# A change to a kernel

A Trainium2 kernel in raw Bass. Each change is traced through the code before it is run; then its result is given, and at the end why.

## The inputs

From the reference program:

~~~python
kernel_name = 'mk_seq_preln_d1_jaxref_r8_93ebb0'
_drawn_inputs = setup_inputs
def setup_inputs(seed: int=0):
    np.random.seed(seed)
    _w = jnp.asarray
    def _L0_attn_setup():
        import jax, jax.numpy as jnp
        import numpy as np
        from jax import lax
        N_EMBD = 128
        N_HEAD = 16
        HEAD_DIM = N_EMBD // N_HEAD
        EPS = 1e-06
        B, T = (4, 256)
        def _feature_map(x):
            return jax.nn.elu(x) + 1.0
        key = jax.random.key(seed)
        ks = jax.random.split(key, 5)
        scale = 1.0 / np.sqrt(N_EMBD)
        return {'x': jax.random.normal(ks[0], (B, T, N_EMBD), jnp.float32), 'W_attn': jax.random.normal(ks[1], (N_EMBD, 3 * N_EMBD), jnp.float32) * scale, 'b_attn': jax.random.normal(ks[2], (3 * N_EMBD,), jnp.float32) * 0.01, 'W_proj': jax.random.normal(ks[3], (N_EMBD, N_EMBD), jnp.float32) * scale, 'b_proj': jax.random.normal(ks[4], (N_EMBD,), jnp.float32) * 0.01}
    _L0_attn_in = _L0_attn_setup()
    def _L0_ffn_setup():
        import jax, jax.numpy as jnp
        import numpy as np
        B, S, D = (4, 256, 128)
        EXP = 4
        H = EXP * D
        E = 8
        TOP_K = 2
        key = jax.random.key(seed)
        ks = jax.random.split(key, 8)
        scale1 = 1.0 / np.sqrt(D)
        scale2 = 1.0 / np.sqrt(H)
        x = jax.random.normal(ks[0], (B, S, D), dtype=jnp.float32)
        W1 = jax.random.uniform(ks[1], (E, D, H), jnp.float32, -scale1, scale1)
        b1 = jax.random.uniform(ks[2], (E, H), jnp.float32, -scale1, scale1)
        W2 = jax.random.uniform(ks[3], (E, H, D), jnp.float32, -scale2, scale2)
        b2 = jax.random.uniform(ks[4], (E, D), jnp.float32, -scale2, scale2)
        Wr = jax.random.uniform(ks[5], (D, E), jnp.float32, -scale1, scale1)
        br = jax.random.uniform(ks[6], (E,), jnp.float32, -scale1, scale1)
        return {'input_emb': x, 'W1': W1, 'b1': b1, 'W2': W2, 'b2': b2, 'Wr': Wr, 'br': br}
    _L0_ffn_in = _L0_ffn_setup()
    _d = {'L0_attn_x': _L0_attn_in['x'], 'L0_attn_W_attn': _L0_attn_in['W_attn'], 'L0_attn_b_attn': _L0_attn_in['b_attn'], 'L0_attn_W_proj': _L0_attn_in['W_proj'], 'L0_attn_b_proj': _L0_attn_in['b_proj'], 'L0_ffn_W1': _L0_ffn_in['W1'], 'L0_ffn_b1': _L0_ffn_in['b1'], 'L0_ffn_W2': _L0_ffn_in['W2'], 'L0_ffn_b2': _L0_ffn_in['b2'], 'L0_ffn_Wr': _L0_ffn_in['Wr'], 'L0_ffn_br': _L0_ffn_in['br']}
    _x0 = _d['L0_attn_x']
    _d['L0_attn_x'] = jax.random.normal(jax.random.fold_in(jax.random.key(seed), 1), (16, 256, 128), dtype=_x0.dtype)
    del _x0
    return _d
def setup_inputs(seed=0):
    import zlib
    import numpy as np
    out = dict(_drawn_inputs(seed))
    spreads = {}
    factors = {'L0_attn_b_attn': 3.594, 'L0_attn_b_proj': 3.761, 'L0_ffn_b1': 3.826, 'L0_ffn_b2': 3.225}
    for name, (base, spread) in spreads.items():
        noise = np.random.default_rng([zlib.crc32(name.encode()), seed]).standard_normal(out[name].shape)
        drawn = base * np.exp(spread * noise) if base else spread * noise
        out[name] = jnp.asarray(drawn.astype(out[name].dtype))
    for name, factor in factors.items():
        out[name] = (out[name] * factor).astype(out[name].dtype)
    return out
~~~

## The kernel

This version passes the check below. Parts that the changes do not touch are left out, as marked.

~~~python
from contextlib import ExitStack
import concourse.bass as bass
from concourse import mybir
F32 = mybir.dt.float32
F16 = mybir.dt.float16
BF16 = mybir.dt.bfloat16
I32 = mybir.dt.int32
ALU = mybir.AluOpType
ACT = mybir.ActivationFunctionType
AX = mybir.AxisListType
def block_kernel(nc, x_d, wqkv_d, bqkv_d, wproj_d, bproj_d, w1_d, b1_d, w2_d, b2_d, wr_d, br_d, out_d):
    P = 128
    SEQS, T, D = x_d.shape
    NT = SEQS * T // P
    U = SEQS
    TPU = T // P
    H, DH = 16, D // 16
    E, _, HID = w1_d.shape
    HC = HID // P
    DV = DH + 1
    KV = DV * DH
    LN_EPS, DEN_EPS = 1e-5, 1e-6
    LOADS = 4
# ... lines 24 to 37 stand in the diff
        def sem(name):
            return ctx.enter_context(nc.semaphore(name))
        ps = ctx.enter_context(nc.psum_tensor("ps", [P, 8, 512], F32))
        x = sb("x", [P, NT, D])
        wqkv = sb("wqkv", [P, 3 * D])
        bqkv = sb("bqkv", [P, 3 * D])
        wproj = sb("wproj", [P, D])
# ... lines 45 to 47 left out
        w1h = sb("w1h", [P, E, HID], F16)
        w1l = sb("w1l", [P, E, HID], F16)
        w2h = sb("w2h", [P, E, HC, D], F16)
        w2l = sb("w2l", [P, E, HC, D], F16)
# ... lines 52 to 54 left out
        b1s = sb("b1s", [P, E * HC])
        b2p = sb("b2p", [3, E, D], BF16)
        ones3 = sb("ones3", [3, P], BF16)
        ident = sb("ident", [P, P])
# ... lines 59 to 62 left out
        iota = sb("iota", [P, E])
# ... lines 64 to 66 left out
        xn_s = sb("xn_s", [P, 2, TPU, D])
        xT_s = sb("xT_s", [P, 2, T])
        work = sb("work", [P, 2 * H * KV])
        qk = sb("qk", [P, NT, 2 * D])
        vaug = sb("vaug", [P, NT, H, DV])
        kv_s = sb("kv_s", [P, 2, TPU, H, KV])
# ... lines 73 to 102 stand in the diff
        stats_done = sem("stats_done")
        rstd_done = sem("rstd_done")
# ... lines 105 to 123 left out
        x2_done = sem("x2_done")
        var2_done = sem("var2_done")
# ... lines 126 to 138 stand in the diff
        wmax_done = sem("wmax_done")
        wall_done = sem("wall_done")
        scale_done = sem("scale_done")
        whi_done = sem("whi_done")
# ... lines 143 to 156 stand in the diff
                    body(it * 2 + par, par)
        def tiles(t, u):
            return t[:, bass.ds(u * TPU, TPU)]
        @block.sync
        def _(sp):
            for g in range(LOADS):
                sp.dma_start(x[:, g * TPL:(g + 1) * TPL, :], xv[:, g * TPL:(g + 1) * TPL, :]).then_inc(x_in[g], 16)
            sp.dma_start(wf[:, 0, :].rearrange("p (e h) -> p e h", e=E), w1_d.rearrange("e d h -> d e h")).then_inc(w1_in, 16)
            sp.dma_start(wf[:, 1, :].rearrange("p (e c d) -> p e c d", e=E, c=HC),
                         w2_d.rearrange("e (c p) d -> p e c d", p=P)).then_inc(w2_in, 16)
            sp.wait_ge(pfx_done, NT + 2 * TPU)
            sp.dma_start(b2r, b2_d.rearrange("e d -> (e d)").unsqueeze(0)).then_inc(small_in[6], 16)
# ... lines 169 to 178 stand in the diff
            nc.gpsimd.memset(ones[:], 1.0).then_inc(pchain, 1)
            nc.gpsimd.memset(ones3[:], 1.0).then_inc(const_done, 1)
            nc.gpsimd.memset(neghalf[:], -0.5).then_inc(const_done, 1)
            nc.gpsimd.memset(vaug[:, :, :, DH:DV], 1.0).then_inc(const_done, 1)
            nc.gpsimd.iota(iota_i[:], [[1, E]], base=0, channel_multiplier=0).then_inc(pchain, 1)
            pool.wait_ge(pchain, 3)
            nc.gpsimd.affine_select(out=ident[:], in_=ident[:], compare_op=ALU.not_equal, fill=1.0, base=0,
                                    pattern=[[-1, P]], channel_multiplier=1).then_inc(const_done, 1)
# ... lines 187 to 192 stand in the diff
            def kv_products(u, par):
                pool.wait_ge(phi_done, u + 3)
                pool.wait_ge(pfx_done, u * 2 + 2)
                for a in range(TPU):
                    k = qk[:, bass.ds(u * TPU + a, 1), D:2 * D].rearrange("p a (h i) -> p (a h) i", i=DH)
                    v = vaug[:, bass.ds(u * TPU + a, 1), :, :].rearrange("p a h j -> p (a h) j")
                    nc.gpsimd.tensor_tensor(kv_s[:, par, a].rearrange("p h (j i) -> p h j i", j=DV),
                                            k.unsqueeze(2).broadcast_to([P, H, DV, DH]),
                                            v.unsqueeze(3).broadcast_to([P, H, DV, DH]), ALU.mult).then_inc(kv_done, 1)
            units(pool, kv_products, 0, U // 2)
            pool.wait_ge(wmax_done, 3)
            nc.gpsimd.partition_all_reduce(sc[:, 4:7], sc[:, 0:3], P, bass.bass_isa.ReduceOp.max).then_inc(wall_done, 1)
            units(pool, kv_products, U // 2, U)
            pool.wait_ge(small_in[1], 16)
            for g in range(LOADS):
                xg = x[:, g * TPL:(g + 1) * TPL, :]
# ... lines 209 to 214 stand in the diff
            act.dma_start(bqkv[:, :], bqkv_d.partition_broadcast(P)).then_inc(small_in[0], 16)
            act.dma_start(bproj[:, :], bproj_d.partition_broadcast(P)).then_inc(small_in[1], 16)
# ... lines 217 to 221 left out
            nc.scalar.activation(b1T[:, :], ps[:, 6, 0:E * HC], ACT.Copy).then_inc(b1T_out, 1)
# ... lines 223 to 245 left out
            nc.scalar.activation(b1s[:], b1T[:], ACT.Abs).then_inc(wabs_done, 1)
            act.wait_ge(scale_done, 1)
            nc.scalar.activation(w1h[:].rearrange("p e h -> p (e h)"), wf[:, 0], ACT.Copy, scale=sc[:, 12:13]).then_inc(whi_done, 1)
            nc.scalar.activation(w2h[:].rearrange("p e c d -> p (e c d)"), wf[:, 1], ACT.Copy, scale=sc[:, 13:14]).then_inc(whi_done, 1)
            nc.scalar.activation(b1s[:], b1T[:], ACT.Copy, scale=sc[:, 17:18]).then_inc(achain, 1)
            def copy_yT(u, par):
                act.wait_ge(yT_done, u + 1)
                act.wait_ge(proj_done, u + 1)
# ... lines 254 to 281 stand in the diff
            def link(ins):
                count["chain"] += 1
# ... lines 284 to 291 stand in the diff
                with dve.Fori(0, TPL // 4) as i:
                    for j in range(4):
                        t = i * 4 + (j + g * TPL)
                        nc.vector.bn_stats(st[:, bass.ds(t, 1), :].rearrange("p a s -> p (a s)"),
                                           x[:, bass.ds(t, 1), :].rearrange("p a d -> p (a d)")).then_inc(bn_done, 1)
            dve.wait_ge(bn_done, NT)
# ... lines 298 to 311 left out
            def norm(u, par, which, done):
                for a in range(TPU):
                    t = u * TPU + a
                    ins = nc.vector.tensor_scalar(xn_s[:, par, a], x[:, bass.ds(t, 1), :].rearrange("p a d -> p (a d)"),
# ... lines 316 to 350 left out
            def attend(u, par):
                for a in range(TPU):
# ... lines 353 to 356 left out
                    for g, (h0, h1) in enumerate(HEADS):
                        n = h1 - h0
                        ins = nc.vector.tensor_tensor(
# ... lines 360 to 363 left out
                for a in range(TPU):
                    t = u * TPU + a
                    dve.wait_ge(m_done, t + 3)
                    nc.vector.tensor_reduce(nd[:, bass.ds(t, 1), :].rearrange("p a n -> p (a n)"),
                                            m_s[:, a].rearrange("p (n i) -> p n i", i=DH), AX.X, ALU.add).then_inc(red_done, 1)
            dve.wait_ge(phi_done, U + 2)
            units(dve, attend, 0, U)
            dve.wait_ge(wall_done, 1)
            i32 = lambda a, b: sc[:, a:b].bitcast(I32)
# ... lines 373 to 387 stand in the diff
            ndv = nd[:, :, :].rearrange("p t (h j) -> p t h j", j=DV)
            link(nc.vector.tensor_scalar(rd[:, :, :], ndv[:, :, :, DH], DEN_EPS, None, ALU.add))
            link(nc.vector.reciprocal(rd[:, :, :], rd[:, :, :]))
            dve.wait_ge(xb_done, LOADS)
            def quotient(u, par):
                nc.vector.tensor_tensor(xn_s[:, par].rearrange("p a (h j) -> p a h j", j=DH),
# ... lines 394 to 423 left out
            nc.vector.tensor_tensor(b2hml[:, 2], b2f, b2hml[:, 1], ALU.subtract).then_inc(b2_done, 1)
            dve.wait_ge(b2_done, 1)
            dve.wait_ge(rstd_done, 2)
            norm(0, 0, 1, norm2_done)
            norm(1, 1, 1, norm2_done)
            dve.wait_ge(small_in[4], 16)
# ... lines 430 to 440 stand in the diff
                for par in range(2):
                    u = it * 2 + par
                    dve.wait_ge(lg_done, u + 3)
                    nc.vector.tensor_tensor(tiles(lg, u), ps[:, 6 + par, 0:TPU * E].rearrange("p (a e) -> p a e", a=TPU),
                                            br[:, :].unsqueeze(1).broadcast_to([P, TPU, E]), ALU.add).then_inc(lgs_done, 1)
            with dve.Fori(0, U // 2 - 1) as it:
# ... lines 447 to 449 left out
            over_e = lambda a: a.unsqueeze(2).broadcast_to([P, NT, E])
# ... lines 451 to 462 left out
            link(nc.vector.scalar_tensor_tensor(out=r8[:, 2], in0=r8[:, 1], scalar=-3.4e38, in1=r8[:, 2],
                                                op0=ALU.mult, op1=ALU.add))
            top(r8[:, 2], r1[:, 1, :], r1[:, 6, :], r8[:, 0], r8[:, 3])
            nc.vector.tensor_tensor(r1[:, 3, :], r1[:, 1, :], r1[:, 0, :], ALU.subtract).then_inc(gap_done, 1)
            dve.wait_ge(gexp_done, 1)
            link(nc.vector.tensor_scalar(r1[:, 2, :], r1[:, 4, :], 1.0, None, ALU.add))
# ... lines 469 to 503 stand in the diff
            pe.wait_ge(small_in[5], 16)
            nc.tensor.transpose(ps[:, 6, 0:E * HC], b1r[:, :], ident[0:E * HC, 0:E * HC]).then_inc(b1T_done, 1)
            def turn(bank, par, done):
                for a in range(TPU):
                    ins = nc.tensor.transpose(ps[:, bank, a * P:(a + 1) * P], xn_s[:, par, a], ident[:, :])
                ins.then_inc(done, 1)
# ... lines 510 to 515 left out
            def qkv(it, last):
                for par in range(2):
# ... lines 518 to 520 left out
                    for a in range(TPU):
                        ins = nc.tensor.matmul(ps[:, 2 + 2 * par + a, 0:3 * D], xT_s[:, par, a * P:(a + 1) * P], wqkv[:, :],
# ... lines 523 to 531 left out
            def prefix(u, par):
                for a in range(TPU):
                    pe.wait_ge(kv_done, u * TPU + (a + 1))
                    pe.wait_ge(m_done, u * TPU + (a + 1))
                    for g, (h0, h1) in enumerate(HEADS):
# ... lines 537 to 540 left out
                        ins = nc.tensor.matmul(o, tri[:, :], kv[a], start=(a == 0), stop=True)
# ... lines 542 to 549 left out
            def proj(it, last):
                for par in range(2):
# ... lines 552 to 554 left out
                    for a in range(TPU):
                        ins = nc.tensor.matmul(ps[:, 2 + par, a * P:(a + 1) * P], xT_s[:, par, a * P:(a + 1) * P], wproj[:, :],
# ... lines 557 to 570 left out
            def router(it, last):
                for par in range(2):
                    u = it * 2 + par
                    pe.wait_ge(x2T_out, u + 1)
                    pe.wait_ge(lgs_done, u + 1)
                    for a in range(TPU):
                        ins = nc.tensor.matmul(ps[:, 6 + par, a * E:(a + 1) * E], xT_s[:, par, a * P:(a + 1) * P], wr[:, :],
                                               start=True, stop=True)
# ... lines 579 to 619 stand in the diff
    import numpy as _np
    import concourse.bacc as _bacc
# ... lines 622 to 633 left out
~~~

## The check

Each version is built for the chip and then run in the instruction-level simulator with its race detector on. The run must end, and the outputs must be finite and agree with the reference within bounds. A version can fail by a data race, a semaphore race, a deadlock, NaN or inf, wrong values, a read of memory that it has not written, or a refusal by the build. The simulator fills memory that was never written with NaN and refuses most reads of bytes that still belong to an earlier tile.

## Change 1, to the kernel above

~~~diff
--- before.py
+++ after.py
@@ -24,14 +24,29 @@
     TPL = NT // LOADS
     assert TPU == 2 and D == P and U % 2 == 0
     HEADS = [(0, 6), (6, 11), (11, 16)]
-    X_SCALE = 2.0 ** 11
+    X_SCALE = 2.0 ** 4
     W_TOP = 2.0 ** 9
     H_TOP = 2.0 ** 14
-    TOK = 512
-    NB = NT * P // TOK
-    SUB = TOK // P
+    TOP = 2
+    RT = [18, NT - 18]
+    R = len(RT)
+    T0 = [sum(RT[:r]) for r in range(R)]
+    RB = [TOP * n + E - 1 for n in RT]
+    B0 = [sum(RB[:r]) for r in range(R)]
+    NBLK = sum(RB)
+    BODY = 6
+    ITERS = NBLK // BODY
+    MIX_FROM = RB[0] // BODY
+    MIX = RT[0] // (ITERS - MIX_FROM)
+    TAIL = 7
+    DEPTH = 3
+    MID = NT * P // 2
+    assert NBLK % BODY == 0 and MIX * (ITERS - MIX_FROM) == RT[0] and RT[1] % TAIL == 0
     xv = x_d.rearrange("s (a p) d -> p (s a) d", p=P)
     ov = out_d.rearrange("s (a p) d -> p (s a) d", p=P)
+    x2_rows = nc.dram_tensor("x2_rows", [NT * P, D], F32).ap()
+    y_rows = nc.dram_tensor("y_rows", [NBLK * P, D], F32).ap()
+    x2v = x2_rows.rearrange("(t p) c -> p t c", p=P)
     with ExitStack() as ctx:
         def sb(name, shape, dt=F32):
             return ctx.enter_context(nc.sbuf_tensor(name, shape, dt))
@@ -73,30 +88,75 @@
         nd = sb("nd", [P, NT, H * DV])
         rd = sb("rd", [P, NT, H])
         lg = sb("lg", [P, NT, E])
-        r8 = sb("r8", [P, 5, NT, E])
+        r8 = sb("r8", [P, 4, NT, E])
         r1 = sb("r1", [P, 8, NT])
-        routed = sb("routed", [P, NT, E])
+        ident_h = sb("ident_h", [P, P], F16)
+        ones_h = sb("ones_h", [P, P], F16)
+        before_h = sb("before_h", [P, P], F16)
+        count_i = sb("count_i", [P, P], I32)
+        slot_of = sb("slot_of", [P, P], F16)
+        block_of = sb("block_of", [P, NBLK], F16)
+        block_f = sb("block_f", [P, NBLK])
+        full_at = sb("full_at", [P, max(RT)])
+        token_of = sb("token_of", [P, NT], F16)
+        in_round = sb("in_round", [P, E, NT])
+        in_row = sb("in_row", [P, R, E])
         b2hml = sb("b2hml", [1, 3, E * D], BF16)
         sc = sb("sc", [P, 24])
         ndf = nd[:, :, :].rearrange("p t n -> p (t n)")
-        xTh = ndf[:, 0:NT * P // 2].bitcast(F16)
-        xTl = ndf[:, NT * P // 2:NT * P].bitcast(F16)
         kvf = kv_s[:, :, :, :, :].rearrange("p b a h n -> p (b a h n)")
         b2r, b2s, b2f = (kvf[0:1, n * E * D:(n + 1) * E * D] for n in range(3))
         te = work[:, 0:4 * T * 2].rearrange("p (w a t d) -> p w a t d", w=2, a=2, t=TPU)
         t_s, e_s = te[:, 0], te[:, 1]
         m_s = work[:, :].rearrange("p (a n) -> p a n", a=2)
-        h32 = qk[:, 0:16, :].rearrange("p (b c n) d -> p b c (n d)", b=2, c=HC)
-        hh = vaug[:, 0:15, :, :].rearrange("p t h d -> p (t h d)")[:, 0:2048].bitcast(F16).rearrange(
-            "p (b c n) -> p b c n", b=2, c=HC)
-        hl = vaug[:, 15:31, :, :].rearrange("p t h d -> p (t h d)")[:, 0:2048].bitcast(F16).rearrange(
-            "p (b c n) -> p b c n", b=2, c=HC)
+        def places(region):
+            at = [0]
+            def place(n, dt=F32):
+                words = n if dt in (F32, I32) else n // 2
+                at[0] += words
+                assert at[0] <= region.shape[1]
+                v = region[:, at[0] - words:at[0]]
+                return v if dt == F32 else v.bitcast(dt)
+            return place
+        in_qk = places(qk[:, :, :].rearrange("p t d -> p (t d)"))
+        x2_words = in_qk(2 * TPU * D)
+        x2row = x2_words.bitcast(F16).rearrange("p (b a c) -> p b a c", b=2, a=TPU)
+        slot_hot = in_qk(TOP * NT * P, F16).rearrange("p (c t s) -> p c t s", c=TOP, t=NT)
+        HB = RB[0] + 1
+        block_hot = in_qk(TOP * NT * HB, F16).rearrange("p (c t n) -> p c t n", c=TOP, t=NT)
+        block_eq = in_qk(TOP * NT * HB, F16).rearrange("p (c t n) -> p c t n", c=TOP, t=NT)
+        in_nd = places(ndf)
+        xg_words = in_nd(BODY * D)
+        xg = xg_words.bitcast(F16).rearrange("p (b c) -> p b c", b=BODY)
+        xgT = in_nd(DEPTH * 2 * P, F16).rearrange("p (b c) -> p b c", b=DEPTH)
+        pre = in_nd(DEPTH * HC * P).rearrange("p (b c n) -> p b c n", b=DEPTH, c=HC)
+        hh = in_nd(DEPTH * HC * P, F16).rearrange("p (b c n) -> p b c n", b=DEPTH, c=HC)
+        hl = in_nd(DEPTH * HC * P, F16).rearrange("p (b c n) -> p b c n", b=DEPTH, c=HC)
+        in_v = places(vaug[:, :, :, :].rearrange("p t h d -> p (t h d)"))
+        ysb = in_v(DEPTH * D).rearrange("p (b d) -> p b d", b=DEPTH)
+        yg = in_v(TAIL * TOP * D).rearrange("p (b c d) -> p b c d", b=TAIL, c=TOP)
+        ids = in_v(NBLK, I32)
+        ix = in_v(BODY, I32)
+        ixy = in_v(TAIL * TOP, I32).rearrange("p (b c) -> p b c", b=TAIL)
+        expert_i = in_v(NBLK, I32)
+        pos_i = in_v(NT * TOP, I32).rearrange("p (t c) -> p t c", c=TOP)
+        part_i = in_v(2 * NT * TOP, I32).rearrange("p (w t c) -> p w t c", w=2, c=TOP)
+        part_h = in_v(2 * NT * TOP, F16).rearrange("p (w t c) -> p w t c", w=2, c=TOP)
+        pos_f = in_v(NT * TOP).rearrange("p (t c) -> p t c", c=TOP)
+        picked = in_v(NT * E, F16).rearrange("p (t e) -> p t e", e=E)
+        tot, upto, ahead = (in_v(E * NT).rearrange("p (e t) -> p e t", e=E) for _ in range(3))
+        pos8 = in_v(NT * E).rearrange("p (t e) -> p t e", e=E)
+        cnt, nblk, ends, base = (in_v(R * E).rearrange("p (r e) -> p r e", r=R) for _ in range(4))
+        full = in_v(R * E * max(RT)).rearrange("p (r e j) -> p r e j", r=R, e=E)
+        slot_past = in_qk(RB[0] * E)
+        expert_f = in_qk(NBLK)
         x_in = [sem(f"x_in{g}") for g in range(LOADS)]
         wq_in = sem("wq_in")
         w1_in = sem("w1_in")
         w2_in = sem("w2_in")
         small_in = [sem(f"small_in{g}") for g in range(7)]
         const_done = sem("const_done")
+        table_done = sem("table_done")
         chain = sem("chain")
         pchain = sem("pchain")
         achain = sem("achain")
@@ -126,13 +186,10 @@
         norm2_done = sem("norm2_done")
         x2T_done = sem("x2T_done")
         x2T_out = sem("x2T_out")
-        xh_done = sem("xh_done")
-        xl_done = sem("xl_done")
         lg_done = sem("lg_done")
         lgs_done = sem("lgs_done")
         gap_done = sem("gap_done")
         gexp_done = sem("gexp_done")
-        routed_done = sem("routed_done")
         b1T_done = sem("b1T_done")
         b1T_out = sem("b1T_out")
         wabs_done = sem("wabs_done")
@@ -143,14 +200,37 @@
         wlo_done = sem("wlo_done")
         b2_done = sem("b2_done")
         b2_in = sem("b2_in")
+        out_done = sem("out_done")
+        xh_done = sem("xh_done")
+        xl_done = sem("xl_done")
+        x2_stored = [sem(f"x2_stored{b}") for b in range(2)]
+        picked_done = sem("picked_done")
+        count_done = sem("count_done")
+        part_done = sem("part_done")
+        slot_hot_done = sem("slot_hot_done")
+        block_eq_done = sem("block_eq_done")
+        block_hot_done = sem("block_hot_done")
+        inverse_done = sem("inverse_done")
+        ids_done = sem("ids_done")
+        expert_done = sem("expert_done")
+        ix_done = sem("ix_done")
+        ixy_done = sem("ixy_done")
+        gathered = [sem(f"gathered{b}") for b in range(BODY)]
+        turn_done = sem("turn_done")
+        turn_out = sem("turn_out")
         up_done = sem("up_done")
-        relu1_done = sem("relu1_done")
+        pre_done = sem("pre_done")
         hi_done = sem("hi_done")
         lo_done = sem("lo_done")
         down_done = sem("down_done")
-        acc_done = sem("acc_done")
-        out_done = sem("out_done")
+        y_out = sem("y_out")
+        y_stored = [sem(f"y_stored{b}") for b in range(DEPTH)]
+        y_gathered = [sem(f"y_gathered{b}") for b in range(TAIL)]
+        mix_half = sem("mix_half")
+        mix_done = sem("mix_done")
         block = ctx.enter_context(nc.Block())
+        def stored_before(n, b):
+            return len(range(b, n, DEPTH))
         def units(eng, body, first, end):
             with eng.Fori(first // 2, end // 2) as it:
                 for par in range(2):
@@ -169,10 +249,27 @@
             sp.wait_ge(b2_done, 1)
             for r in range(3):
                 sp.dma_start(b2p[r:r + 1, :, :].rearrange("p e d -> p (e d)"), b2hml[0:1, r, :]).then_inc(b2_in, 16)
-            for b in range(NB):
-                sp.wait_ge(acc_done, (b + 1) * E * SUB + 2 * SUB)
-                sp.dma_start(ov[:, b * SUB:(b + 1) * SUB, :], x[:, b * SUB:(b + 1) * SUB, :]).then_inc(out_done, 16)
-            sp.wait_ge(out_done, 16 * NB)
+            def store_x2(u, par):
+                sp.wait_ge(xl_done, u + 1)
+                sp.dma_start(x2v[:, bass.ds(u * TPU, TPU), :], x2_words.rearrange("p (b a d) -> p b a d", b=2, a=TPU)[:, par]).then_inc(x2_stored[par], 16)
+            units(sp, store_x2, 0, U)
+            def store_y(n, j):
+                sp.wait_ge(y_out, n + 3)
+                sp.dma_start(y_rows[bass.ds(n * P, P), :], ysb[:, j % DEPTH]).then_inc(y_stored[j % DEPTH], 16)
+            def store_out(t, n):
+                sp.wait_ge(mix_done, t + (n + TAIL))
+                sp.dma_start(ov[:, bass.ds(t, n), :], x[:, bass.ds(t, n), :]).then_inc(out_done, 16)
+            with sp.Fori(0, MIX_FROM) as it:
+                for j in range(BODY):
+                    store_y(it * BODY + j, j)
+            with sp.Fori(MIX_FROM, ITERS) as it:
+                for j in range(BODY):
+                    store_y(it * BODY + j, j)
+                store_out(it * MIX + (-MIX_FROM * MIX), MIX)
+            with sp.Fori(0, RT[1] // TAIL) as it:
+                for s in range(TAIL):
+                    store_out(it * TAIL + (T0[1] + s), 1)
+            sp.wait_ge(out_done, 16 * (ITERS - MIX_FROM + RT[1]))
         @block.gpsimd
         def _(pool):
             nc.gpsimd.memset(ident[:], 0.0).then_inc(pchain, 1)
@@ -187,6 +284,26 @@
             nc.gpsimd.affine_select(out=tri[:], in_=ones[:], compare_op=ALU.is_ge, fill=0.0, base=0,
                                     pattern=[[1, P]], channel_multiplier=-1).then_inc(const_done, 1)
             nc.gpsimd.tensor_copy(iota[:], iota_i[:]).then_inc(const_done, 1)
+            nc.gpsimd.memset(ones_h[:], 1.0).then_inc(table_done, 1)
+            nc.gpsimd.memset(in_round[:], 1.0).then_inc(table_done, 1)
+            nc.gpsimd.memset(in_row[:], 1.0).then_inc(table_done, 1)
+            nc.gpsimd.iota(count_i[:], [[1, P]], base=0, channel_multiplier=0).then_inc(table_done, 1)
+            pool.wait_ge(const_done, 6)
+            pool.wait_ge(table_done, 4)
+            nc.gpsimd.tensor_copy(ident_h[:], ident[:]).then_inc(table_done, 1)
+            nc.gpsimd.affine_select(out=before_h[:], in_=ones_h[:], compare_op=ALU.is_ge, fill=0.0, base=-1,
+                                    pattern=[[1, P]], channel_multiplier=-1).then_inc(table_done, 1)
+            for r in range(R):
+                nc.gpsimd.memset(in_round[:, :, T0[r]:T0[r] + 1], 0.0).then_inc(table_done, 1)
+            nc.gpsimd.memset(in_row[:, :, 0:1], 0.0).then_inc(table_done, 1)
+            nc.gpsimd.tensor_copy(slot_of[:], count_i[:]).then_inc(table_done, 1)
+            nc.gpsimd.tensor_copy(block_of[:], count_i[:, 0:NBLK]).then_inc(table_done, 1)
+            nc.gpsimd.tensor_copy(block_f[:], count_i[:, 0:NBLK]).then_inc(table_done, 1)
+            nc.gpsimd.tensor_scalar(full_at[:], count_i[:, 0:max(RT)], float(P), None, ALU.mult).then_inc(table_done, 1)
+            pool.wait_ge(table_done, 13)
+            nc.gpsimd.iota(count_i[:, 0:NT], [[P, NT]], base=-MID, channel_multiplier=1).then_inc(table_done, 1)
+            pool.wait_ge(table_done, 14)
+            nc.gpsimd.tensor_copy(token_of[:], count_i[:, 0:NT]).then_inc(table_done, 1)
             pool.wait_ge(const_done, 6)
             pool.wait_ge(stats_done, 1)
             nc.gpsimd.tensor_tensor(rstd[:, 0, :], lnt[:, 4, :], neghalf[:], ALU.pow).then_inc(rstd_done, 1)
@@ -209,6 +326,50 @@
                 nc.gpsimd.tensor_tensor(xg, xg, bproj[:, :].unsqueeze(1).broadcast_to([P, TPL, D]), ALU.add).then_inc(xb_done, 1)
             pool.wait_ge(var2_done, 1)
             nc.gpsimd.tensor_tensor(rstd[:, 1, :], lnt[:, 4, :], neghalf[:], ALU.pow).then_inc(rstd_done, 1)
+            for r in range(R):
+                rt = slice(T0[r], T0[r] + RT[r])
+                for c in range(TOP):
+                    pool.wait_ge(block_eq_done, r * TOP + (c + 1))
+                    nc.gpsimd.tensor_tensor(block_hot[:, c, rt, 0:RB[r]], block_eq[:, c, rt, 0:RB[r]],
+                                            token_of[:, rt].unsqueeze(2).broadcast_to([P, RT[r], RB[r]]),
+                                            ALU.mult).then_inc(block_hot_done, 1)
+            for b in range(2):
+                pool.wait_ge(x2_stored[b], 16 * (U // 2 + 1))
+            def gather_x(n, j):
+                pool.wait_ge(turn_done, n + 1)
+                nc.gpsimd.tensor_copy(ix[:, j:j + 1], ids[:, bass.ds(n, 1)]).then_inc(ix_done, 1)
+                pool.wait_ge(ix_done, n + 1)
+                pool.nop(nofuse=True)
+                nc.gpsimd.indirect_dma_start(out=xg_words[:, j * D:(j + 1) * D], out_offset=None, in_=x2_rows,
+                                             in_offset=bass.IndirectOffsetOnAxis(ap=ix[:, j:j + 1], axis=0)).then_inc(gathered[j], 16)
+            def gather_y(t, s, rows):
+                pool.wait_ge(mix_done, t + 1)
+                nc.gpsimd.tensor_copy(ixy[:, s, :], pos_i[:, bass.ds(t, 1), :].rearrange("p a c -> p (a c)")).then_inc(ixy_done, 1)
+                pool.wait_ge(ixy_done, t + 1)
+                pool.nop(nofuse=True)
+                for c in range(TOP):
+                    nc.gpsimd.indirect_dma_start(out=yg[:, s, c], out_offset=None, in_=rows,
+                                                 in_offset=bass.IndirectOffsetOnAxis(ap=ixy[:, s, c:c + 1], axis=0)
+                                                 ).then_inc(y_gathered[s], 16)
+            pool.wait_ge(ids_done, 1)
+            with pool.Fori(0, MIX_FROM) as it:
+                for j in range(BODY):
+                    gather_x(it * BODY + j, j)
+            def mixed(it):
+                for j in range(BODY):
+                    gather_x(it * BODY + j, j)
+                for b in range(DEPTH):
+                    pool.wait_ge(y_stored[b], 16 * (1 + stored_before(RB[0], b)))
+                for s in range(MIX):
+                    gather_y(it * MIX + (s - MIX_FROM * MIX), s, y_rows[0:RB[0] * P, :])
+            pool.wait_ge(ids_done, 2)
+            with pool.Fori(MIX_FROM, ITERS) as it:
+                mixed(it)
+            for b in range(DEPTH):
+                pool.wait_ge(y_stored[b], 16 * (1 + stored_before(NBLK, b)))
+            with pool.Fori(0, RT[1] // TAIL) as it:
+                for s in range(TAIL):
+                    gather_y(it * TAIL + (T0[1] + s), s, y_rows)
         @block.scalar
         def _(act):
             act.dma_start(wqkv[:, :], wqkv_d).then_inc(wq_in, 16)
@@ -254,28 +415,43 @@
                 nc.scalar.activation(xT_s[:, par, :], ps[:, par, 0:T], ACT.Copy).then_inc(yT_out, 1)
             units(act, copy_yT, 0, U)
             def copy_x2T(u, par):
+                act.wait_ge(norm2_done, u + 1)
+                act.wait_ge(x2_stored[par], (u - par) * 8 + 16)
+                nc.scalar.activation(x2row[:, par, :, 0:D], xn_s[:, par], ACT.Copy, scale=X_SCALE).then_inc(xh_done, 1)
                 act.wait_ge(x2T_done, u + 1)
                 act.wait_ge(lg_done, u + 1)
-                act.wait_ge(xl_done, u + 1)
                 nc.scalar.activation(xT_s[:, par, :], ps[:, 4 + par, 0:T], ACT.Copy).then_inc(x2T_out, 1)
-                nc.scalar.activation(xTh[:, bass.ds(u * T, T)], ps[:, 4 + par, 0:T], ACT.Copy, scale=X_SCALE).then_inc(xh_done, 1)
             units(act, copy_x2T, 0, U)
             act.wait_ge(gap_done, 1)
             nc.scalar.activation(r1[:, 4, :], r1[:, 3, :], ACT.Exp).then_inc(gexp_done, 1)
             act.wait_ge(achain, 1)
-            def hidden(b, e):
-                for c in range(HC):
-                    n = b * (E * HC) + (e * HC + c)
-                    act.wait_ge(up_done, n + 1)
-                    act.wait_ge(lo_done, n + 1)
-                    nc.scalar.activation(h32[:, e % 2, c], ps[:, c, :], ACT.Relu, bias=b1s[:, e * HC + c:e * HC + c + 1],
-                                         scale=sc[:, 18:19]).then_inc(relu1_done, 1)
-                    act.wait_ge(relu1_done, n + HC + 1)
-                    act.wait_ge(down_done, b * E + (e + 1))
-                    nc.scalar.activation(hh[:, e % 2, c], h32[:, e % 2, c], ACT.Copy).then_inc(hi_done, 1)
-            with act.Fori(0, NB) as b:
-                for e in range(E):
-                    hidden(b, e)
+            def copy_turned(n, j):
+                act.wait_ge(turn_done, n + (BODY + 1))
+                act.wait_ge(up_done, n + 1)
+                nc.scalar.activation(xgT[:, j % DEPTH], ps[:, j % 2, 0:2 * P], ACT.Copy).then_inc(turn_out, 1)
+            def hidden_high(n, j):
+                act.wait_ge(pre_done, n + (DEPTH + 1))
+                act.wait_ge(down_done, n + 1)
+                nc.scalar.activation(hh[:, j % DEPTH], pre[:, j % DEPTH], ACT.Relu).then_inc(hi_done, 1)
+            def copy_y(it, j):
+                act.wait_ge(down_done, it * BODY + (j + DEPTH + 1))
+                act.wait_ge(y_stored[j % DEPTH], it * (16 * BODY // DEPTH) + 16 * (j // DEPTH + 1))
+                nc.scalar.activation(ysb[:, j % DEPTH], ps[:, 5 + j % 2, 0:D], ACT.Copy).then_inc(y_out, 1)
+            copy_turned(0, 0)
+            copy_turned(1, 1)
+            hidden_high(0, 0)
+            copy_turned(2, 2)
+            def act_steps(it, last):
+                for j in range(BODY):
+                    n = it * BODY + j
+                    if not last or j + 1 < BODY:
+                        hidden_high(n + 1, j + 1)
+                    copy_y(it, j)
+                    if not last or j + 3 < BODY:
+                        copy_turned(n + 3, j + 3)
+            with act.Fori(0, ITERS - 1) as it:
+                act_steps(it, False)
+            act_steps(ITERS - 1, True)
         @block.vector
         def _(dve):
             count = {"chain": 0}
@@ -284,8 +460,9 @@
                 ins.then_inc(chain, 1)
                 dve.wait_ge(chain, count["chain"])
             for s, n in ((qkv_free, 4), (phi_done, 2), (pfx_done, 2 * TPU), (m_done, 2), (red_done, 2), (proj_done, 2), (lg_done, 2),
-                         (xl_done, 2), (x2_done, 2), (lgs_done, 2), (relu1_done, HC), (lo_done, 2 * HC), (down_done, 2),
-                         (acc_done, 2 * SUB)):
+                         (x2_done, 2), (lgs_done, 2), (x2_stored[0], 16), (x2_stored[1], 16), (turn_done, BODY), (turn_out, 2),
+                         (up_done, DEPTH), (pre_done, DEPTH), (lo_done, DEPTH), (down_done, DEPTH), (y_out, 2), (mix_done, TAIL),
+                         *((s, 16) for s in y_stored)):
                 dve.sem_inc(s, n)
             for g in range(LOADS):
                 dve.wait_ge(x_in[g], 16)
@@ -373,15 +550,14 @@
             EXPONENT = 0x7F800000
             link(nc.vector.tensor_scalar(sc[:, 8:10], sc[:, 4:6], 1e-18, None, ALU.max))
             link(nc.vector.tensor_scalar(i32(10, 12), i32(8, 10), EXPONENT, None, ALU.bitwise_and))
-            link(nc.vector.reciprocal(sc[:, 8:10], sc[:, 10:12]))
-            link(nc.vector.tensor_scalar(sc[:, 12:14], sc[:, 8:10], W_TOP, None, ALU.mult))
             link(nc.vector.scalar_tensor_tensor(out=sc[:, 14:15], in0=sc[:, 10:11], scalar=2.0 * D, in1=sc[:, 6:7],
                                                 op0=ALU.mult, op1=ALU.add))
             link(nc.vector.tensor_scalar(i32(15, 16), i32(14, 15), EXPONENT, None, ALU.bitwise_and))
             link(nc.vector.reciprocal(sc[:, 16:17], sc[:, 15:16]))
+            link(nc.vector.reciprocal(sc[:, 9:10], sc[:, 11:12]))
+            link(nc.vector.tensor_scalar(sc[:, 13:14], sc[:, 9:10], W_TOP, None, ALU.mult))
             link(nc.vector.tensor_scalar(sc[:, 17:18], sc[:, 16:17], H_TOP, None, ALU.mult))
-            nc.vector.scalar_tensor_tensor(out=sc[:, 18:19], in0=sc[:, 17:18], scalar=1.0 / (W_TOP * X_SCALE),
-                                           in1=sc[:, 10:11], op0=ALU.mult, op1=ALU.mult)
+            link(nc.vector.tensor_scalar(sc[:, 12:13], sc[:, 17:18], 1.0 / X_SCALE, None, ALU.mult))
             link(nc.vector.tensor_tensor(sc[:, 19:20], sc[:, 17:18], sc[:, 13:14], ALU.mult))
             nc.vector.reciprocal(sc[:, 20:21], sc[:, 19:20]).then_inc(scale_done, 1)
             dve.wait_ge(red_done, NT + 2)
@@ -430,11 +606,12 @@
             def route(it, last):
                 for par in range(2):
                     u = it * 2 + par
+                    dve.wait_ge(xh_done, u + 1)
+                    nc.vector.scalar_tensor_tensor(out=x2row[:, par, :, D:2 * D], in0=xn_s[:, par], scalar=X_SCALE,
+                                                   in1=x2row[:, par, :, 0:D], op0=ALU.mult,
+                                                   op1=ALU.subtract).then_inc(xl_done, 1)
                     dve.wait_ge(x2T_out, u + 1)
-                    dve.wait_ge(xh_done, u + 1)
-                    nc.vector.scalar_tensor_tensor(out=xTl[:, bass.ds(u * T, T)], in0=xT_s[:, par], scalar=X_SCALE,
-                                                   in1=xTh[:, bass.ds(u * T, T)], op0=ALU.mult,
-                                                   op1=ALU.subtract).then_inc(xl_done, 1)
+                    dve.wait_ge(xl_done, u + 1)
                 if not last:
                     for par in range(2):
                         norm(it * 2 + par + 2, par, 1, norm2_done)
@@ -469,35 +646,105 @@
             link(nc.vector.reciprocal(r1[:, 7, :], r1[:, 2, :]))
             link(nc.vector.tensor_scalar(r1[:, 2, :], r1[:, 7, :], sc[:, 20:21], None, ALU.mult))
             link(nc.vector.tensor_tensor(r1[:, 7, :], r1[:, 2, :], r1[:, 4, :], ALU.mult))
-            link(nc.vector.tensor_tensor(r8[:, 1], r8[:, 1], over_e(r1[:, 2, :]), ALU.mult))
-            link(nc.vector.tensor_tensor(r8[:, 3], r8[:, 3], over_e(r1[:, 7, :]), ALU.mult))
-            link(nc.vector.tensor_tensor(routed[:, :, :], r8[:, 1], r8[:, 3], ALU.add))
+            nc.vector.tensor_tensor(picked, r8[:, 1], r8[:, 3], ALU.add).then_inc(picked_done, 1)
+            dve.wait_ge(count_done, 1)
+            flat = lambda v: v.rearrange("p a b -> p (a b)")
+            link(nc.vector.tensor_copy(tot, ps[:, 1, 0:NT * E].rearrange("p (t e) -> p e t", e=E)))
+            dve.wait_ge(table_done, 15)
+            link(nc.vector.tensor_tensor_scan(flat(upto), flat(in_round[:, :, :]), flat(tot), 0.0, ALU.mult, ALU.add))
+            for r in range(R):
+                nc.vector.tensor_copy(cnt[:, r, :], upto[:, :, T0[r] + RT[r] - 1]).then_inc(chain, 1)
+            count["chain"] += R
+            link(nc.vector.tensor_tensor(ahead, upto, tot, ALU.subtract))
+            link(nc.vector.tensor_tensor(full, cnt.unsqueeze(3).broadcast_to([P, R, E, max(RT)]),
+                                         full_at[:, :].unsqueeze(1).unsqueeze(1).broadcast_to([P, R, E, max(RT)]), ALU.is_gt))
+            link(nc.vector.tensor_reduce(nblk, full, AX.X, ALU.add))
+            link(nc.vector.tensor_tensor_scan(flat(ends), flat(in_row[:, :, :]), flat(nblk), 0.0, ALU.mult, ALU.add))
+            link(nc.vector.tensor_tensor(base, ends, nblk, ALU.subtract))
+            for r in range(R):
+                link(nc.vector.tensor_scalar(base[:, r, :], base[:, r, :], float(P), float(B0[r] * P), ALU.mult, ALU.add))
+            for r in range(R):
+                rt = slice(T0[r], T0[r] + RT[r])
+                link(nc.vector.tensor_tensor(ahead[:, :, rt], ahead[:, :, rt],
+                                             base[:, r, :].unsqueeze(2).broadcast_to([P, E, RT[r]]), ALU.add))
+            link(nc.vector.tensor_tensor(pos8, ps[:, 0, 0:NT * E].rearrange("p (t e) -> p t e", e=E),
+                                         ahead.rearrange("p e t -> p t e"), ALU.add))
+            for c, hot in enumerate((r8[:, 1], r8[:, 3])):
+                link(nc.vector.tensor_tensor(r8[:, 0], hot, pos8, ALU.mult))
+                link(nc.vector.tensor_reduce(pos_f[:, :, c], r8[:, 0], AX.X, ALU.add))
+            link(nc.vector.tensor_copy(pos_i, pos_f))
+            link(nc.vector.tensor_scalar(part_i[:, 0], pos_i, P - 1, None, ALU.bitwise_and))
+            link(nc.vector.tensor_scalar(part_i[:, 1], pos_i, P.bit_length() - 1, None, ALU.logical_shift_right))
+            nc.vector.tensor_copy(part_h, part_i).then_inc(part_done, 1)
+            dve.wait_ge(part_done, 1)
+            def slots(r):
+                rt = slice(T0[r], T0[r] + RT[r])
+                for c in range(TOP):
+                    nc.vector.tensor_tensor(block_eq[:, c, rt, 0:RB[r]],
+                                            block_of[:, B0[r]:B0[r] + RB[r]].unsqueeze(1).broadcast_to([P, RT[r], RB[r]]),
+                                            part_h[:, 1, rt, c].unsqueeze(2).broadcast_to([P, RT[r], RB[r]]),
+                                            ALU.is_equal).then_inc(block_eq_done, 1)
+                    nc.vector.tensor_tensor(slot_hot[:, c, rt, :], slot_of[:, :].unsqueeze(1).broadcast_to([P, RT[r], P]),
+                                            part_h[:, 0, rt, c].unsqueeze(2).broadcast_to([P, RT[r], P]),
+                                            ALU.is_equal).then_inc(slot_hot_done, 1)
+            def tokens(r):
+                dve.wait_ge(inverse_done, r + 1)
+                nc.vector.tensor_scalar(ids[:, B0[r]:B0[r] + RB[r]], ps[:, 7, 0:RB[r]], float(MID), None, ALU.add).then_inc(ids_done, 1)
+            slots(0)
+            slots(1)
+            for r in range(R):
+                past = slot_past[:, 0:RB[r] * E].rearrange("p (n e) -> p n e", e=E)
+                link(nc.vector.tensor_tensor(past, ends[:, r, :].unsqueeze(1).broadcast_to([P, RB[r], E]),
+                                             block_f[:, 0:RB[r]].unsqueeze(2).broadcast_to([P, RB[r], E]), ALU.is_le))
+                link(nc.vector.tensor_reduce(expert_f[:, B0[r]:B0[r] + RB[r]], past, AX.X, ALU.add))
+            nc.vector.tensor_scalar(expert_i, expert_f, float(E - 1), None, ALU.min).then_inc(expert_done, 1)
+            tokens(0)
             for w, (hi, lo) in enumerate(((w1h[:].rearrange("p e h -> p (e h)"), w1l[:].rearrange("p e h -> p (e h)")),
                                           (w2h[:].rearrange("p e c d -> p (e c d)"), w2l[:].rearrange("p e c d -> p (e c d)")))):
                 dve.wait_ge(whi_done, w + 1)
                 nc.vector.scalar_tensor_tensor(out=lo, in0=wf[:, w], scalar=sc[:, 12 + w:13 + w], in1=hi,
                                                op0=ALU.mult, op1=ALU.subtract).then_inc(wlo_done, 1)
-            def low(b, e):
-                for c in range(HC):
-                    n = b * (E * HC) + (e * HC + c)
-                    dve.wait_ge(hi_done, n + 1)
-                    dve.wait_ge(down_done, b * E + (e + 1))
-                    nc.vector.tensor_tensor(hl[:, e % 2, c], h32[:, e % 2, c], hh[:, e % 2, c], ALU.subtract).then_inc(lo_done, 1)
-            def gate(b, e):
-                dve.wait_ge(down_done, b * E + (e + 3))
-                for s in range(SUB):
-                    t = b * SUB + s
-                    dve.wait_ge(acc_done, (b * E + (e + 1)) * SUB + (s + 1))
-                    xt = x[:, bass.ds(t, 1), :].rearrange("p a d -> p (a d)")
-                    nc.vector.scalar_tensor_tensor(out=xt, in0=ps[:, 4 + e % 2, s * P:(s + 1) * P],
-                                                   scalar=routed[:, bass.ds(t, 1), e], in1=xt,
-                                                   op0=ALU.mult, op1=ALU.add).then_inc(acc_done, 1)
-            with dve.Fori(0, NB) as b:
-                for e in range(E):
-                    low(b, e)
-                    if e >= 1:
-                        gate(b, e - 1)
-                gate(b, E - 1)
+            tokens(1)
+            dve.wait_ge(expert_done, 1)
+            def hidden_pre(n, j):
+                dve.wait_ge(up_done, n + (DEPTH + 1))
+                dve.wait_ge(lo_done, n + 1)
+                e = dve.value_load(expert_i[0:1, bass.ds(n, 1)], min_val=0, max_val=E - 1)
+                nc.vector.tensor_tensor(pre[:, j % DEPTH], ps[:, 2 + j % DEPTH, :].rearrange("p (c n) -> p c n", c=HC),
+                                        b1s[:, bass.ds(e * HC, HC)].unsqueeze(2).broadcast_to([P, HC, P]),
+                                        ALU.add).then_inc(pre_done, 1)
+            def hidden_low(n, j):
+                dve.wait_ge(hi_done, n + 1)
+                dve.wait_ge(down_done, n + 1)
+                nc.vector.scalar_tensor_tensor(out=hl[:, j % DEPTH], in0=pre[:, j % DEPTH], scalar=0.0, in1=hh[:, j % DEPTH],
+                                               op0=ALU.max, op1=ALU.subtract).then_inc(lo_done, 1)
+            def mix(t, s, seen):
+                dve.wait_ge(y_gathered[s], seen)
+                xt = x[:, bass.ds(t, 1), :].rearrange("p a d -> p (a d)")
+                nc.vector.scalar_tensor_tensor(out=xt, in0=yg[:, s, 0], scalar=r1[:, 2, bass.ds(t, 1)], in1=xt,
+                                               op0=ALU.mult, op1=ALU.add).then_inc(mix_half, 1)
+                dve.wait_ge(mix_half, t + 1)
+                nc.vector.scalar_tensor_tensor(out=xt, in0=yg[:, s, 1], scalar=r1[:, 7, bass.ds(t, 1)], in1=xt,
+                                               op0=ALU.mult, op1=ALU.add).then_inc(mix_done, 1)
+            def dve_steps(it, mixing, last):
+                for j in range(BODY):
+                    n = it * BODY + j
+                    if not last or j + 1 < BODY:
+                        hidden_pre(n + 1, j + 1)
+                    hidden_low(n, j)
+                if mixing:
+                    for s in range(MIX):
+                        mix(it * MIX + (s - MIX_FROM * MIX), s, it * (16 * TOP) + (1 - MIX_FROM) * 16 * TOP)
+            hidden_pre(0, 0)
+            with dve.Fori(0, MIX_FROM) as it:
+                dve_steps(it, False, False)
+            with dve.Fori(MIX_FROM, ITERS - 1) as it:
+                dve_steps(it, True, False)
+            dve_steps(ITERS - 1, True, True)
+            with dve.Fori(0, RT[1] // TAIL) as it:
+                for s in range(TAIL):
+                    before = (ITERS - MIX_FROM) if s < MIX else 0
+                    mix(it * TAIL + (T0[1] + s), s, it * (16 * TOP) + (before + 1) * 16 * TOP)
         @block.tensor
         def _(pe):
             pe.wait_ge(const_done, 6)
@@ -579,41 +826,79 @@
                     ins.then_inc(lg_done, 1)
                 if not last:
                     for par in range(2):
-                        pe.wait_ge(xh_done, it * 2 + (par + 1))
                         turn_x2(it * 2 + par + 2, par)
             with pe.Fori(0, U // 2 - 1) as it:
                 router(it, False)
             router(U // 2 - 1, True)
-            pe.wait_ge(xl_done, U + 2)
+            pe.wait_ge(table_done, 15)
+            pe.wait_ge(picked_done, 1)
+            nc.tensor.matmul(ps[:, 0, 0:NT * E], before_h[:, :], picked.rearrange("p t e -> p (t e)"), start=True, stop=True)
+            nc.tensor.matmul(ps[:, 1, 0:NT * E], ones_h[:, :], picked.rearrange("p t e -> p (t e)"),
+                             start=True, stop=True).then_inc(count_done, 1)
+            for r in range(R):
+                if r:
+                    pe.wait_ge(ids_done, r)
+                for c in range(TOP):
+                    pe.wait_ge(slot_hot_done, r * TOP + (c + 1))
+                    pe.wait_ge(block_hot_done, r * TOP + (c + 1))
+                    for t in range(T0[r], T0[r] + RT[r]):
+                        first, last = t == T0[r] and c == 0, t == T0[r] + RT[r] - 1 and c == TOP - 1
+                        ins = nc.tensor.matmul(ps[:, 7, 0:RB[r]], slot_hot[:, c, t, :], block_hot[:, c, t, 0:RB[r]],
+                                               start=first, stop=last)
+                ins.then_inc(inverse_done, 1)
             pe.wait_ge(wlo_done, 2)
             pe.wait_ge(b2_in, 16 * 3)
-            def up(b, e):
-                xh, xl = (v[:, bass.ds(b * TOK, TOK)] for v in (xTh, xTl))
+            pe.wait_ge(expert_done, 1)
+            def expert(n):
+                return pe.value_load(expert_i[0:1, bass.ds(n, 1)], min_val=0, max_val=E - 1)
+            def turn_block(it, j):
+                n = it * BODY + j
+                pe.wait_ge(gathered[j % BODY], (it + j // BODY) * 16 + 16)
+                pe.wait_ge(turn_out, n + 1)
+                for w in range(2):
+                    ins = nc.tensor.matmul(ps[:, j % 2, w * P:(w + 1) * P], xg[:, j % BODY, w * D:(w + 1) * D], ident_h[:, :],
+                                           start=True, stop=True)
+                ins.then_inc(turn_done, 1)
+            def up(n, j):
+                e = expert(n)
+                pe.wait_ge(turn_out, n + 3)
+                pe.wait_ge(pre_done, n + 1)
+                xh, xl = xgT[:, j % DEPTH, 0:P], xgT[:, j % DEPTH, P:2 * P]
                 for c in range(HC):
-                    n = b * (E * HC) + (e * HC + c)
-                    pe.wait_ge(relu1_done, n + 1)
-                    cs = slice(c * P, (c + 1) * P)
-                    nc.tensor.matmul(ps[:, c, :], w1h[:, e, cs], xh, start=True, stop=False)
-                    nc.tensor.matmul(ps[:, c, :], w1h[:, e, cs], xl, start=False, stop=False)
-                    nc.tensor.matmul(ps[:, c, :], w1l[:, e, cs], xh, start=False, stop=True).then_inc(up_done, 1)
-            def down(b, e):
-                pe.wait_ge(acc_done, (b * E + (e + 1)) * SUB)
-                pe.wait_ge(lo_done, (b * E + (e + 3)) * HC)
-                for s in range(SUB):
-                    o = ps[:, 4 + e % 2, s * P:(s + 1) * P]
-                    tok = slice(s * P, (s + 1) * P)
-                    nc.tensor.matmul(o, ones3[:, :], b2p[:, e, :], start=True, stop=False)
-                    for c in range(HC):
-                        nc.tensor.matmul(o, hh[:, e % 2, c, tok], w2h[:, e, c, :], start=False, stop=False)
-                        nc.tensor.matmul(o, hh[:, e % 2, c, tok], w2l[:, e, c, :], start=False, stop=False)
-                        ins = nc.tensor.matmul(o, hl[:, e % 2, c, tok], w2h[:, e, c, :], start=False, stop=(c == HC - 1))
+                    o = ps[:, 2 + j % DEPTH, c * P:(c + 1) * P]
+                    wh, wl = (w[:, bass.ds(e, 1), c * P:(c + 1) * P].rearrange("p a h -> p (a h)") for w in (w1h, w1l))
+                    nc.tensor.matmul(o, wh, xh, start=True, stop=False)
+                    nc.tensor.matmul(o, wh, xl, start=False, stop=False)
+                    ins = nc.tensor.matmul(o, wl, xh, start=False, stop=True)
+                ins.then_inc(up_done, 1)
+            def down(n, j):
+                e = expert(n)
+                pe.wait_ge(y_out, n + 1)
+                pe.wait_ge(lo_done, n + (DEPTH + 1))
+                o = ps[:, 5 + j % 2, 0:D]
+                nc.tensor.matmul(o, ones3[:, :], b2p[:, bass.ds(e, 1), :].rearrange("p a d -> p (a d)"), start=True, stop=False)
+                for c in range(HC):
+                    wh, wl = (w[:, bass.ds(e, 1), c, :].rearrange("p a d -> p (a d)") for w in (w2h, w2l))
+                    nc.tensor.matmul(o, hh[:, j % DEPTH, c], wh, start=False, stop=False)
+                    nc.tensor.matmul(o, hh[:, j % DEPTH, c], wl, start=False, stop=False)
+                    ins = nc.tensor.matmul(o, hl[:, j % DEPTH, c], wh, start=False, stop=(c == HC - 1))
                 ins.then_inc(down_done, 1)
-            with pe.Fori(0, NB) as b:
-                up(b, 0)
-                for e in range(E):
-                    if e + 1 < E:
-                        up(b, e + 1)
-                    down(b, e)
+            def pe_steps(it, last):
+                for j in range(BODY):
+                    n = it * BODY + j
+                    if not last or j + 2 < BODY:
+                        up(n + 2, j + 2)
+                    down(n, j)
+                    if not last or j + 3 < BODY:
+                        turn_block(it, j + 3)
+            turn_block(0, 0)
+            up(0, 0)
+            turn_block(0, 1)
+            up(1, 1)
+            turn_block(0, 2)
+            with pe.Fori(0, ITERS - 1) as it:
+                pe_steps(it, False)
+            pe_steps(ITERS - 1, True)
 _INS = ['L0_attn_x', 'L0_attn_W_attn', 'L0_attn_b_attn', 'L0_attn_W_proj', 'L0_attn_b_proj', 'L0_ffn_W1', 'L0_ffn_b1',
         'L0_ffn_W2', 'L0_ffn_b2', 'L0_ffn_Wr', 'L0_ffn_br']
 def kernel(**inputs):
~~~

### Trace

Step 1. Hunks in order.
- Constants: X_SCALE 2^4. NT=32, U=16, RT=[18,14], RB=[43,35], B0=[0,43], NBLK=78, BODY=6, ITERS=13, MIX_FROM=7, MIX=3, TAIL=7. Adds DRAM x2_rows and y_rows.
- Buffers: r8 goes from 5 to 4 planes, routed goes, small tables come; aliases are laid over qk, nd and vaug.
- Semaphores: xh/xl/acc/relu1/routed are changed or removed; about 30 are added.
- SP: stores of x2, y and out.
- Pool: tables, block_hot, indirect gathers of x and y.
- ACT: x2row high half, copy_turned, hidden_high, copy_y.
- DVE: presets, scales, low half, counting, ids, hidden_pre, hidden_low, mix.
- PE: counts in banks 0/1, inverse in 7, turns in 0/1, up in 2..4, down in 5/6.

Step 2. Do the alias regions fit? qk has 8192 words: 512+4096+1408+1408+344+78 = 7846. nd has 4608: 768+384+1536+768+768 = 4224. vaug has 4608: 384+1792+78+6+14+78+64+128+64+64+128+768+256+64+288 = 4182. All fit. New tensors cost 768+512+256+156+312+72+64+1024+64 = 3228 bytes and 2048 bytes are freed, so growth is 1180 bytes. The whole total depends on left-out lines and cannot be formed.

Step 3. Tables. `table_done` reaches 4, then 5, 6, 8, 9, 10..13, then 14 and 15. Each overwrite, such as the second iota into count_i, follows a wait on its readers (`pool.wait_ge(table_done, 13)`). Token values run from -2048 to 2047, exact in F16. An empty slot sums to 0 and becomes token 2048, a legal row.

Step 4. x2 path. ACT waits `x2_stored[par] >= (u - par) * 8 + 16`: u=0 needs 16 (the preset), u=2 needs 32, u=14 needs 128, seven stores. DVE waits xh_done before the low half and increments xl_done, on which SP stores. The next norm overwrites xn_s only after x2T_out, xh_done and xl_done. The removed PE wait on xh_done protected a second ACT read of banks 4/5 that no longer exists. The Pool's later wait 16*9 = 144 covers all eight stores. Sound.

Step 5. Counting. in_round resets the scan at t=0 and t=18 of each expert; a round holds at most 36+7 = 43 blocks. before_h keeps k<m, the exclusive prefix. PE fills banks 0 and 1 after picked_done, which follows ACT's gexp_done and so its earlier bank reads. Bank 7 for r=1 waits ids_done 1. Pool's ids_done 1 covers blocks 0..41 of its first loop; block 42 lies in round 0 as well. No fault.

Step 6. Expert pipeline, block n. Presets: turn_done 6, turn_out 2, up/pre/lo/down 3, y_out 2.
- turn_block waits turn_out n+1, so copies through n-2 are done: right for bank j%2.
- up waits turn_out n+3 (its own copy) and pre_done n+1 (block n-3 read): right for bank 2+j%3.
- hidden_high and hidden_low wait down_done n+1, so downs through n-3 are done; hidden_pre waits lo_done n+1, lows through n-3.
- copy_y waits down_done n+4 and y_stored 16*(2*it + j//3 + 1): n=7 needs 48, the preset plus two stores.
- gather_x(n) waits turn_done n+1: n=6 needs 7, which is the turn of block 0, the last reader of slot 0.
All depths match their presets.

Step 7. The y gathers. The same test: does the preset of mix_done match the depth of slots? Preset: `(mix_done, TAIL)`, 7. gather_y does `pool.wait_ge(mix_done, t + 1)`, so it requires t+1-7 real mixes. That fits a ring of seven slots. In `mixed`, however, the slot is s in range(MIX), a ring of three: slot 0 takes t=0, 3, 6, ...

it=7, t=0,1,2: waits 1..3, passed by the preset; yg slots 0..2 filled.
it=8, t=3, slot 0: waits mix_done >= 4, still passed by the preset alone. Reuse of slot 0 needs mix(0), that is mix_done >= 8. So this wait orders nothing.

Step 8. Does something else order gather_y(3) after mix(0)? Before it in it=8 the Pool runs gather_x for n=48..53; the last waits turn_done >= 54, less the preset 48 turns, block 47. PE issues turn 47 in the step of n=44, after down(44). DVE issues mix(0) at the end of it=7, after hidden_low(47), and hidden_low(47) comes after hidden_pre(48), which needs up(48). Turn 47 therefore precedes mix(0) rather than following it. The y_stored waits ask for blocks through 42 and were already met at it=7. `ixy_done` is Pool's own count. No wait closes it.

So the DMA writes `yg[:, 0, c]` for t=3 while DVE's `in0=yg[:, 0, 0]` for t=0 may be unread; in likely timing the gather even comes early. `ixy[:, 0, :]` is likewise rewritten with no wait on the t=0 gathers that use it. The Trainium skill's DMA page makes the completion semaphore the only ordering an author has, and the Pool never waits on y_gathered.

Step 9. Side effect: `dve.wait_ge(y_gathered[s], seen)` with seen=32 for it=7 may also be fed by increments of t=3's DMAs on the same semaphore. The DMA page warns that two in-flight DMAs on one semaphore let a count pass early.

Step 10. Tail: t=18, slot 0, waits 19, that is 12 mixes, while slot 0's last user is t=15, needing 16. The y_stored wait through block 77 follows hidden_low(77), but mix(15..17) comes after that on DVE. Open as well. The second tail trip, t=25, waits 26, 19 mixes, t=18 done: right. The preset fits only the seven-slot loop.

Step 11. Could the run stop earlier? At it=7 Pool waits for block 42 stored; down(42) needs turns through 44, gathered through 47 by then. No deadlock.

Step 12. Forecast: the unordered reuse of yg (and ixy) between gather_y(t+3) and mix(t) is present on every schedule as a missing order, and should be reported as a data race. The shared y_gathered count (semaphore race) ranks second, wrong values third, and an allocation refusal is a small residual risk.

Verdict before the run: it fails with a data race (chance of passing: 6 in 100).

### Result

The version failed with a data race.

~~~text
RaceCondition: Single-core race (core 0)
WRITE(vaug) without proper synchronization with prior op READ(vaug) that updates y_gathered0 to 16, but this WRITE only waited on y_gathered0 >= 0.
Prior Instruction I-837 :  PL DMACopy out=[dt.float32@vaug_set+384:[[4608, 128], [1, 128]]] in=[dt.float32@y_rows_set:[[128, 5504], [1, 128]], dt.int32@vaug_set+2260:[[4608, 128], [1, 1]], R[Pool_last_index_835]] queue=qPoolDynamic mode=Copy oob_is_err=True cce_op=AluOpType.bypass single_packet=False ant_dge_precooked=False  update:S[y_gathered0]+=16
Current Instruction I-822 :  PL TensorCopy out=[dt.int32@vaug_set+2260:[[4608, 128], [1, 2]]] in=[dt.int32@vaug_set:R[Pool_tmp_831][[4608, 128], [1, 2]]]  update:S[ixy_done]++1
~~~

## Trying a fix

Step 8 found this for `ixy` as well as `yg`. The `TensorCopy` at `vaug_set+2260` rewrites `ixy[:, 0, :]` while the first `DMACopy` on `y_gathered0` may still read it. `mixed` reuses three slots, the preset admits seven. Step 10's tail entry needs the same order.

~~~diff
--- before.py
+++ after.py
@@ -361,4 +361,5 @@
                 for b in range(DEPTH):
                     pool.wait_ge(y_stored[b], 16 * (1 + stored_before(RB[0], b)))
+                pool.wait_ge(mix_done, it * MIX + (TAIL - MIX_FROM * MIX))
                 for s in range(MIX):
                     gather_y(it * MIX + (s - MIX_FROM * MIX), s, y_rows[0:RB[0] * P, :])
@@ -368,4 +369,5 @@
             for b in range(DEPTH):
                 pool.wait_ge(y_stored[b], 16 * (1 + stored_before(NBLK, b)))
+            pool.wait_ge(mix_done, T0[1] + TAIL)
             with pool.Fori(0, RT[1] // TAIL) as it:
                 for s in range(TAIL):
~~~

Trip 7 asks for 7, the preset; trip 8 for 10, so mixes 0..2 have consumed both gathers of each slot before `ixy` or `yg` is rewritten. The tail asks for 25, all 18 round-0 mixes; its later trips already fit seven slots. Deadlock is unlikely: each awaited mix needs only gathers issued earlier, x blocks included. No space is added. A second fault hidden in the expert pipeline or the tail remains the main risk. Chance of passing: 82 in 100.

The patched version passed the check.

The pass fits the cause, but one run tested both waits together, so the tail wait is not proven by itself; the patched version was not run on a chip. The patch cures the fault and adds slightly more order than needed: trip 8's wait for 10 holds t=3 until mix(2), where mix(0) would free slot 0. The seven-slot tail stays, with 25 mending the hand-over from `mixed`.

## Why change 1 failed

The rule comes from the message and the code: a buffer may be rewritten only when a wait, a chain of waits or an explicit drain orders the write after every earlier reader on another queue or engine has finished.

Before the change neither `yg` nor `ixy` existed. DVE mixed straight from banks 4 and 5, a two-slot ring whose `acc_done` preset of 2·SUB matched it.

A chip is exposed too (not run): the gather for t=3 may overwrite `yg` before mix(0) reads it, and the Trainium skill's DMA page leaves completion semaphores as the order.

The trace in hindsight. The forecast was right, by the real cause. Steps 7 and 8 decided it: a preset of 7 against a ring of three, with nothing else on Pool following mix(0). Step 8 also named the `ixy` rewrite, the pair that the message prints; the `yg` pair it put first is not in the message.

Step 2 is false in one sum: vaug "= 4182"; its own terms sum to 4176, still under 4608. Step 1's loose "about 30" new semaphores are 36 by count.

Step 10's tail fault is real in the failing version (t=18, slot 0: 12 mixes waited, 16 needed); the patched version closes it by waiting for all 18 mixes of round 0 before the tail. Its pass also leaves no open failure from steps 3 to 6 and 11 under the simulator. Step 2 left the SBUF total open because lines are left out; the build went through.

To carry over. When one helper with a preset semaphore serves two loops with different ring depths, check in each loop that the wait minus the preset covers the completion of the slot's previous use, or that another wait does, and check again where one loop hands the slots to the other.
